# A change to a kernel

A Trainium2 kernel in raw Bass. Each change is traced through the code before it is run; then its result is given, and at the end why.

## The inputs

The reference program's inputs, by name, type and shape:

~~~text
x: float32 [4, 256, 128]
cond_1024: float32 [4, 128]
L0_cond_W_mod: float32 [128, 768]
L0_cond_b_mod: float32 [768]
L0_cond_W_qkv: float32 [128, 3072]
L0_cond_W_out: float32 [1024, 128]
L0_cond_b_out: float32 [128]
L0_cond_W1: float32 [128, 512]
L0_cond_b1: float32 [512]
L0_cond_W2: float32 [512, 128]
L0_cond_b2: float32 [128]
L1_cond_w_norm1: float32 [128]
L1_cond_t1_w1: float32 [128, 128]
L1_cond_t1_b1: float32 [128]
L1_cond_t1_w2: float32 [128, 256]
L1_cond_t1_b2: float32 [256]
L1_cond_w_norm2: float32 [128]
L1_cond_t2_w1: float32 [128, 128]
L1_cond_t2_b1: float32 [128]
L1_cond_t2_w2: float32 [128, 256]
L1_cond_t2_b2: float32 [256]
L1_cond_wq: float32 [128, 128]
L1_cond_bq: float32 [128]
L1_cond_wk: float32 [128, 128]
L1_cond_bk: float32 [128]
L1_cond_wv: float32 [128, 128]
L1_cond_bv: float32 [128]
L1_cond_wo: float32 [128, 128]
L1_cond_bo: float32 [128]
L1_cond_w_gate: float32 [128, 512]
L1_cond_w_up: float32 [128, 512]
L1_cond_w_down: float32 [512, 128]
L2_cond_wi: float32 [128, 128]
L2_cond_ni: float32 [128]
L2_cond_wf: float32 [128, 128]
L2_cond_nf: float32 [128]
L2_cond_wg: float32 [128, 128]
L2_cond_ng: float32 [128]
L2_cond_wo: float32 [128, 128]
L2_cond_no_: float32 [128]
L2_cond_gn: float32 [128]
L2_cond_wm1: float32 [1024, 128]
L2_cond_nm1: float32 [128]
L2_cond_wm2: float32 [128, 512]
L2_cond_nm2: float32 [512]
L2_cond_wa0: float32 [128, 128]
L2_cond_na0: float32 [128]
L2_cond_wa1: float32 [1152, 128]
L2_cond_na1: float32 [128]
L2_cond_wa2: float32 [128, 576]
L2_cond_na2: float32 [576]
L2_cond_wa3: float32 [768, 128]
L2_cond_ba3: float32 [768]
L2_cond_na3: float32 [128]
L2_cond_wr: float32 [768]
L2_cond_wa4: float32 [768, 768]
L2_cond_ba4: float32 [768]
L2_cond_na4: float32 [768]
L3_cond_norm_g: float32 [128]
L3_cond_norm_b: float32 [128]
L3_cond_Wq: float32 [128, 128]
L3_cond_bq: float32 [128]
L3_cond_Wk: float32 [128, 128]
L3_cond_bk: float32 [128]
L3_cond_Wv: float32 [128, 128]
L3_cond_bv: float32 [128]
L3_cond_emb_W: float32 [128, 256]
L3_cond_emb_b: float32 [256]
L3_cond_sn_g: float32 [128]
L3_cond_sn_b: float32 [128]
L3_cond_out_W: float32 [128, 128]
L3_cond_out_b: float32 [128]
~~~

## The kernel

This version passes the check below. Parts that the changes do not touch are left out, as marked.

~~~python
import concourse.bass as bass
import numpy as np
from concourse import mybir
from contextlib import ExitStack
F32 = mybir.dt.float32
BF16 = mybir.dt.bfloat16
F32R = mybir.dt.float32r
ALU = mybir.AluOpType
ACT = mybir.ActivationFunctionType
AX = mybir.AxisListType.X
P = 128
NB, SEQ = 4, 256
QT = SEQ // P
TT_ = NB * QT
TOK = NB * SEQ
H = 16
DH0, DH1 = 64, 8
INNER = H * DH0
FF = 512
# ... lines 20 to 23 left out
def columns(sizes):
    at, n = {}, 0
    for name, size in sizes:
        at[name] = (n, n + size)
        n += size
    return at, n
W0, W0N = columns([("mod", 768), ("qkv", 3 * INNER), ("out", INNER), ("w1", FF), ("w2", FF)])
# ... lines 31 to 35 left out
COL, COLN = columns([("c", NB), ("b_mod", 6), ("b1", 4), ("t1b1", 1), ("t1b2", 2), ("t2b1", 1), ("t2b2", 2),
                     ("wn1", 1), ("wn2", 1), ("embb", 2), ("ng", 1), ("nb", 1), ("sng", 1), ("snb", 1), ("bk3", 1)])
ROW, ROWN = columns([("gates", 2 * P), ("b_out", P), ("b2", P), ("bqkv1", 3 * P), ("bo1", P), ("ni", P),
# ... lines 39 to 45 left out
TABLES = [("cos", QT * 2 * DH1), ("sin", QT * 2 * DH1), ("ident", P), ("blocks", P),
          ("sel", NB * P), ("inv_n", 11)]
def cond_seq_kernel(nc, x, w0, w1, w2, wa2, w3, col, row, adr, tab, out):
    ctx = ExitStack()
    with ctx:
        sems = {}
        def S(name):
            if name not in sems:
                sems[name] = ctx.enter_context(nc.semaphore(name))
            return sems[name]
        def sb(name, shape, dt=F32):
            return ctx.enter_context(nc.sbuf_tensor(name, shape, dt))
        w0s, w1s, w3s = sb("w0s", [P, W0N]), sb("w1s", [P, W1N]), sb("w3s", [P, W3N])
        w2s = sb("w2s", [P, W2N])
        wa2s = sb("wa2s", [AC, 6 * P])
        cols, rows = sb("cols", [P, COLN]), sb("rows", [P, ROWN])
        adrs = sb("adrs", [NB, ADRN])
        TAB, TABN = columns(TABLES)
        tabs = sb("tabs", [P, TABN])
        ident = tabs[:, slice(*TAB["ident"])]
# ... lines 66 to 68 left out
        def part(t, at, name, a=0, b=None):
            s, e = at[name]
            return t[:, s + a:(e if b is None else s + b)]
        xs = sb("xs", [P, TT_, P])
        xn = sb("xn", [P, TT_, P])
        tab_ = sb("tab_", [P, 2 * TT_, P])
        ta, tb = tab_[:, 0:TT_, :], tab_[:, TT_:2 * TT_, :]
        xT = sb("xT", [P, TOK])
        big = sb("big", [P, 4 * TOK])
        bns = sb("bns", [P, TT_, 6])
        mv = sb("mv", [P, TT_, 2])
        rstd = sb("rstd", [P, TT_])
        gates = sb("gates", [P, NB, 2, P])
# ... lines 82 to 86 left out
        silu_rep = big[:, 0:NB * P].rearrange("p (b d) -> p b d", b=NB)
        def views(area, *named):
            found, n = [], 0
            for shape in named:
                size = int(np.prod(shape))
                v = area[:, n:n + size]
                if len(shape) > 1:
                    names = "abc"[:len(shape)]
                    v = v.rearrange(f"p ({' '.join(names)}) -> p {' '.join(names)}",
                                    **{k: d for k, d in zip(names, shape)})
# ... lines 97 to 102 stand in the diff
        wsum = sb("wsum", [P, len(QUANT)])
        wclip = sb("wclip", [P, len(QUANT)])
        wscale = sb("wscale", [P, len(QUANT)])
        a4s = sb("a4s", [NB, 8])
        a4T = sb("a4T", [P, 6, NB], BF16)
        qmx = xn[:, 0, :]
        km = sb("km", [P, NB])
        ks = sb("ks", [P, NB])
        def placed(name, shape, dt=F32):
            return ctx_area.enter_context(nc.sbuf_tensor(name, shape, dt))
        with ExitStack() as ctx_area:
            qaT = placed("qaT", [P, 4, TOK], F32R)
            kaT = placed("kaT", [P, 4, TOK], F32R)
            kaM = placed("kaM", [P, H, SEQ], F32R)
            vpad = placed("vpad", [P, TOK + 96])
        vtm = vpad[:, 0:TOK].rearrange("p (t d) -> p t d", d=P)
        LAYER1_END = 8 * TOK + H * SEQ + TOK + 96
        AREA = H * SEQ + 8 * SEQ + QT * INNER + 3 * QT * SEQ + 2 * QT * SEQ + QT * INNER + 8 * SEQ
# ... lines 121 to 128 stand in the diff
        u3 = u3.rearrange("p h (j t d) -> p h j t d", j=3, t=4)
        hidn, = views(area[:, U_AT:], (TT_, FF))
        JUNK_AT = U_AT + TT_ * FF
        junk, qi, qiT, hq, hqT = views(areab[:, 2 * JUNK_AT:], (2, FF), (3, TT_, P), (3, TOK), (QT, FF), (2, 4, P))
        CTX_AT = JUNK_AT + (2 * FF + 2 * 3 * TOK + QT * FF + 2 * 4 * P) // 2
        ctx3, = views(area[:, CTX_AT:], (NB, P))
# ... lines 135 to 141 stand in the diff
        qka = big[:, :].rearrange("p (s i t d) -> p s i t d", s=2, i=2, t=QT)
        junk1, = views(tb[:, 4:8, :].rearrange("p t d -> p (t d)").bitcast(BF16), (2, FF))
        aT1 = [big[:, 3584:4096], xT[:, 512:1024]]
        a4 = big[0:NB, 0:3 * 2 * ADA].rearrange("p (a n) -> p a n", a=3)
        params = adrs[:, 0:OUT6]
        w2q = w0s[:, :].bitcast(BF16)[:, 0:W2N]
        wa2q = w0s[0:AC, :].bitcast(BF16)[:, W2N:W2N + 6 * P]
        bank = [ctx.enter_context(nc.psum_tensor(f"bank{i}", [P, 512], F32)) for i in range(8)]
        bankb = [b[:, :].bitcast(BF16) for b in bank]
        block = ctx.enter_context(nc.Block())
        def row_bc(r, n):
            return r.unsqueeze(1).to_broadcast([r.shape[0], n, r.shape[1]])
# ... lines 154 to 181 left out
        WEAVE = {"wa0": 2, "wa1": 12, "wa2": 25, "wa3": 35, "wr": 47, "wa4": 49}
        OUT_STEP = 61
        USE, TOP, WORTH, SCALE, CLIP, TURN, TAKE, PRODUCT, RESULT = 1, 2, 3, 4, 5, 6, 7, 8, 9
        NH = NB * H
# ... lines 186 to 192 stand in the diff
            t = qka[:, b % 2, i].rearrange("p t (h r d) -> p (t h) r d", r=4, d=DH1)
            t = t[:, :, low::2, :] if i == 0 else t[:, :, 2 * low:2 * low + 2, :]
            return t.bitcast(dt) if dt is not F32 else t
        def masked_key(n):
            r, g, at = 32 * (n % 4), n % H // 4, n // H * SEQ
            return kaM[r:r + 32, n % H, :], kaT[r:r + 32, g, at:at + SEQ]
# ... lines 199 to 211 left out
        def _(sp):
            sp.dma_start(cols[:, :], col).then_inc(S("col_in"), 16)
            sp.dma_start(xs[:, :, :], x.rearrange("(t p) d -> p t d", p=P)).then_inc(S("x_in"), 16)
            sp.dma_start(part(w0s, W0, "mod"), w0[:, 0:768]).then_inc(S("wmod_in"), 16)
            sp.dma_start(tabs[:, :], tab).then_inc(S("tab_in"), 16)
            for i in range(3):
                lo, hi = 768 + i * INNER, 768 + (i + 1) * INNER
                sp.dma_start(w0s[:, lo:hi], w0[:, lo:hi]).then_inc(S(("wq0_in", "wk0_in", "wv0_in")[i]), 16)
            sp.dma_start(rows[:, :], row[0, :].partition_broadcast(P)).then_inc(S("row_in"), 16)
            sp.dma_start(w0s[:, 768 + 3 * INNER:W0N], w0[:, 768 + 3 * INNER:W0N]).then_inc(S("w0_in"), 16)
# ... lines 222 to 226 left out
            for half in range(2):
                sp.wait_ge(S("result"), half + 1)
                sp.dma_start(out[half * 512:(half + 1) * 512, :].rearrange("(t p) d -> p t d", p=P),
                             ta[:, half * 4:half * 4 + 4, :]).then_inc(S("out_stored"), 16)
            sp.wait_ge(S("out_stored"), 32)
        @block.gpsimd
# ... lines 233 to 245 stand in the diff
                n, (eps, width) = dev_index(tag), DEVIATIONS[tag]
                for half in which:
                    r = dev2[:, n, 4 * half:4 * half + 4]
                    if tag in STATS:
                        pool.wait_ge(S("stats"), nth(STATS, tag, half))
                        pool.tensor_scalar(r, mv[:, 4 * half:4 * half + 4, 1], eps, None, ALU.add
                                           ).then_inc(S("variance"), 1)
                    else:
                        pool.wait_ge(S("squared"), nth(SQUARED, tag, half))
                        pool.tensor_scalar(r, sq[:, n, 4 * half:4 * half + 4], 1.0 / width, eps, ALU.mult,
# ... lines 256 to 261 left out
            def whole_weights(name, lo=0, hi=None):
                j = QI[name]
                r = AC if name == "wa2" else P
                src = wa2s[:, :] if name == "wa2" else part(w2s, W2, name)
                dst = wa2q[:, :] if name == "wa2" else part(w2q, W2, name)
                src, dst = src[:, lo:hi], dst[:, lo:hi]
                pool.tensor_scalar(src, src, wscale[0:r, j:j + 1], MAGIC, ALU.mult, ALU.add).then_inc(S("wq_step"), 1)
                pool.wait_ge(S("wq_step"), steps[0] + 1)
                pool.tensor_scalar(src, src, MAGIC, 1.0, ALU.subtract, ALU.min).then_inc(S("wq_step"), 1)
# ... lines 271 to 296 left out
            for tag in list(DEVIATIONS)[2:]:
                if tag != "hh":
                    deviation(tag)
                else:
                    for t in range(TT_):
                        pool.wait_ge(S("m2_h"), t + 1)
                        pool.tensor_tensor(hidn[:, t, :], big[:, t * FF:(t + 1) * FF], part(rows, ROW, "nm2"),
                                           ALU.mult).then_inc(S("m2_hn"), 1)
# ... lines 305 to 307 left out
        def _(act):
            def acti(o, i, f, **kw):
                return nc.scalar.activation(o, i, f, **kw)
            act.wait_ge(S("col_in"), 16)
            acti(silu_c[:, :], part(cols, COL, "c"), ACT.Silu).then_inc(S("silu_c"), 1)
            def modulated(tag, half, scale, bias, f=ACT.Identity):
                act.wait_ge(S("normed_T"), nth(NORMS, tag, half))
                for b in (2 * half, 2 * half + 1):
                    acti(xT[:, b * SEQ:(b + 1) * SEQ], bank[6 + half][:, (b % 2) * SEQ:(b % 2 + 1) * SEQ],
                         f, scale=scale(b), bias=bias(b)).then_inc(S("xT"), 1)
            def squares(tag, half, src, into):
# ... lines 319 to 321 left out
                for t in half_of(half):
                    m = acti(into[:, half, (t % 4) * P:(t % 4 + 1) * P], src(t), ACT.Square,
                             accum_out=sq[:, n, t:t + 1])
                m.then_inc(S("squared"), 1)
            def core_exp(A, n, slot, half, gslot, hg, g=None):
                act.wait_ge(S(A.tag + "_max"), n + 1)
                act.wait_ge(S(A.tag + "_T"), n + 1)
                if g is not None:
                    act.wait_ge(S(A.tag + "_norm"), g + 1)
                for q in range(QT):
                    e = acti(A.prob[:, slot, q, :], bank[half][:, q * SEQ:(q + 1) * SEQ], ACT.Exp,
                             bias=nmax[:, half, q:q + 1], accum_out=rsum[:, gslot, q, hg:hg + 1])
                e.then_inc(S(A.tag + "_exp"), 1)
# ... lines 335 to 369 stand in the diff
                    r = AC if name == "wa2" else P
                    src = wa2s[:, :] if name == "wa2" else part(w2s, W2, name)
                    done = wsums[0]
                    if done:
                        act.wait_ge(S("wsum"), done)
                    acti(into[0:r, 0:src.shape[1]], src, ACT.Abs, accum_out=wsum[0:r, j:j + 1]).then_inc(S("wsum"), 1)
                    wsums[0] += 1
# ... lines 377 to 382 stand in the diff
                acti(hid1[:, i, :], bank[3][:, 4 * i:4 * i + 4], ACT.Silu,
                     bias=part(cols, COL, ("t1b1", "t2b1")[i])).then_inc(S("hid1"), 1)
            weight_sums(("wa1", "wa3"), big[:, :].bitcast(BF16))
            act.wait_ge(S("wsum"), wsums[0])
            for half in range(2):
                modulated("n0b", half, lambda b: mod0[:, 4, b:b + 1], lambda b: mod0[:, 3, b:b + 1])
            for u in range(8):
                act.wait_ge(S("m0_hmm"), u + 1)
                j, half = u % 4, u // 4
                acti(big[:, j * TOK + half * 512:j * TOK + half * 512 + 512], bank[u][:, :], ACT.Gelu,
                     bias=part(cols, COL, "b1", j, j + 1)).then_inc(S("m0_h"), 1)
# ... lines 394 to 404 left out
            def high_parts(b):
                for i, x_ in enumerate((ta, tb)):
                    if b >= 2:
                        act.wait_ge(S("a1_part"), 4 * (b - 2) + 2 * (i + 1))
                    acti(hi_of(b, i), x_[:, b * QT:(b + 1) * QT, :].rearrange("p t (h d) -> p (t h) d", d=DH1)
                         .unsqueeze(2).to_broadcast([P, QT * H, 2, DH1]), ACT.Copy).then_inc(S("a1_hi"), 1)
# ... lines 411 to 420 left out
            acti(SRC["wa0"], SRC["wa0"], ACT.Silu).then_inc(S("silu_row"), 1)
            act.sem_inc(S("a1_exp"), 2)
            def ada_square(name):
                n, width = list(ADA_DEVIATIONS).index(name), ADA_DEVIATIONS[name]
                acti(a4[:, 1, 0:width], SRC[name], ACT.Square, accum_out=a4s[:, 2:3]).then_inc(S("ada_square"), 1)
# ... lines 426 to 431 left out
            def weave(i):
                if i == WEAVE["wa2"] - 1:
                    act.wait_ge(S("ada_piece"), ada_pieces("wa2"))
                    acti(a4[:, 0, 0:ADA], a4[:, 2, 0:ADA], ACT.Silu).then_inc(S("silu_row"), 1)
# ... lines 436 to 451 left out
            def take_outputs(half):
                act.wait_ge(S("a1_aTmm"), half + 1)
                acti(aT1[half], bank[6][:, :], ACT.Copy).then_inc(S("a1_aT"), 1)
# ... lines 455 to 457 left out
            for n in range(NH):
# ... lines 459 to 461 left out
                if n + H < NH:
                    dst, src = masked_key(n + H)
                    acti(dst, src, ACT.Copy).then_inc(S("a1_kM"), 1)
# ... lines 465 to 483 left out
            def turned(k):
                name, half = WHOLE[k]
                act.wait_ge(S("whole_T"), k + 1)
                acti(qiT[:, PLACE[name], half * 512:half * 512 + 512], bankb[6 + k % 2][:, 0:512],
                     ACT.Copy).then_inc(S("whole_Ts"), 1)
# ... lines 489 to 533 left out
            def hidden_squares(t):
# ... lines 535 to 537 left out
                m = acti(junk[:, t % 2, :], big[:, t * FF:(t + 1) * FF], ACT.Square,
                         accum_out=sq[:, dev_index("hh"), t:t + 1])
                m.then_inc(S("m2_square"), 1)
                if t % 4 == 3:
                    act.wait_ge(S("m2_square"), t + 1)
                    act.sem_inc(S("squared"), 1)
            def hidden_turned(t):
                act.wait_ge(S("m2_hqT"), t + 1)
                acti(hqT[:, t % 2, :, :], bankb[t % 2][:, 0:512], ACT.Copy).then_inc(S("m2_hqTs"), 1)
            act.wait_ge(S("squared"), 2 * len(SQUARED) - 2)
            for t in range(2 * TT_):
                if t < TT_:
                    act.wait_ge(S("m2_mm"), t + 1)
                    acti(big[:, t * FF:(t + 1) * FF], bank[2 * (t % 2) + 2][:, :], ACT.Silu,
                         scale=am2[:, t // 4, 0, t % 4:t % 4 + 1]).then_inc(S("m2_silu"), 1)
# ... lines 553 to 563 left out
            for half in range(2):
                act.wait_ge(S("l3_kmm"), half + 1)
                acti(fT[:, half * 512:half * 512 + 512], bank[half][:, :], ACT.Identity,
                     bias=part(cols, COL, "bk3")).then_inc(S("l3_k"), 1)
            for b in range(NB):
                act.wait_ge(S("l3_kmax"), b // 2 + 1)
                acti(fT[:, b * SEQ:(b + 1) * SEQ], fT[:, b * SEQ:(b + 1) * SEQ], ACT.Exp, bias=km[:, b:b + 1],
                     accum_out=ks[:, b:b + 1]).then_inc(S("l3_kexp"), 1)
            def exp_queries(half):
                act.wait_ge(S("l3_qsub"), half + 1)
                h4 = slice(4 * half, 4 * half + 4)
                acti(ta[:, h4, :], ta[:, h4, :], ACT.Exp).then_inc(S("l3_qexp"), 1)
            exp_queries(0)
            for half in range(2):
                act.wait_ge(S("l3_kT"), half + 1)
                acti(tb[:, 4 * half:4 * half + 4, :], two(half), ACT.Copy).then_inc(S("l3_kt"), 1)
            exp_queries(1)
            for half in range(2):
                act.wait_ge(S("l3_qT"), half + 1)
                acti(xT[:, half * 512:half * 512 + 512], bank[3 + half][:, :], ACT.Copy).then_inc(S("l3_q"), 1)
                act.wait_ge(S("l3_y"), half + 1)
                acti(ta[:, 4 * half:4 * half + 4, :], two(half), ACT.Copy).then_inc(S("l3_ys"), 1)
# ... lines 586 to 588 left out
        def _(pe):
            mm = nc.tensor.matmul
# ... lines 591 to 612 left out
            def scores(A, n, half, queries, keys):
                pe.wait_ge(S(A.tag + "_exp"), n + 1)
                for q in range(QT):
                    m = mm(bank[half][:, q * SEQ:(q + 1) * SEQ], queries(q), keys, start=True, stop=True)
                m.then_inc(S(A.tag + "_S"), 1)
            def turn(A, n, slot, half):
                pe.wait_ge(S(A.tag + "_exp"), n + 3)
                pe.wait_ge(S(A.tag + "_pT"), n + 1)
                for k in range(QT):
                    for q in range(QT):
                        m = nc.tensor.transpose(bank[2 + half][:, k * SEQ + q * P:k * SEQ + (q + 1) * P],
                                                A.prob[:, slot, q, k * P:(k + 1) * P], ident)
                m.then_inc(S(A.tag + "_T"), 1)
            def values(A, n, half, gslot, hg, v, g=None):
                pe.wait_ge(S(A.tag + "_pT"), n + 3)
                if g is not None:
                    pe.wait_ge(S(A.tag + "_norm"), g + 1)
                for q in range(QT):
                    o = q * SEQ + hg * A.dh
                    for k in range(QT):
                        m = mm(bank[4 + gslot][:, o:o + v(k).shape[1]], A.pT[:, half, k, q * P:(q + 1) * P], v(k),
# ... lines 634 to 723 stand in the diff
                       start=True, stop=True)
            m.then_inc(S("t_mm"), 1)
            pe.wait_ge(S("hid1"), 2)
            for i in range(2):
                for half in range(2):
                    m = mm(bank[4][:, 8 * i + 4 * half:8 * i + 4 * half + 4],
                           part(w1s, W1, ("t1w2", "t2w2")[i], half * P, (half + 1) * P), hid1[:, i, :],
                           start=True, stop=True)
            pe.wait_ge(S("w3_in"), 16)
            for half in range(2):
# ... lines 734 to 740 stand in the diff
                pe.wait_ge(S(ready[0]), ready[1])
                for t in half_of(half):
                    for j in range(4):
                        m = mm(two(to)[:, t % 4, :], big[:, j * TOK + t * P:j * TOK + (t + 1) * P],
                               part(w, at, name, j * P, (j + 1) * P), start=(j == 0), stop=(j == 3))
                m.then_inc(S(tag), 1)
            for u in range(8):
                j, half = u % 4, u // 4
                pe.wait_ge(S("xT"), NB + (4 if u >= 4 else 2))
# ... lines 750 to 757 left out
            pe.sem_inc(S("a1_T"), 3)
            pe.sem_inc(S("a1_PV"), 2)
            normed_T("n1a", 0)
            for t in range(TT_):
                if t % QT == 0:
                    pe.wait_ge(S("xT"), 2 * NB + t // QT + 1)
# ... lines 764 to 773 left out
            mm(bank[4][:, 0:len(QUANT)], ones[:, :], wsum[:, :], start=True, stop=True).then_inc(S("wsum_mm"), 1)
# ... lines 775 to 811 left out
            def turn_outputs(half):
                pe.wait_ge(S("a1_norm"), 2 + 8 * (half + 1))
                for t in half_of(half):
                    m = nc.tensor.transpose(two(6)[:, t % 4, :], att1[:, t, :], ident)
                m.then_inc(S("a1_aTmm"), 1)
# ... lines 817 to 822 left out
            for i in range(NH + 3):
                if i < NH:
                    g, at = i % H // 4, i // H * SEQ
                    if i < H:
                        pe.wait_ge(S("a1_kM0"), i + 1)
                    else:
                        pe.wait_ge(S("a1_kM"), i - H + 1)
# ... lines 830 to 856 left out
            for u in range(16):
                half, j, up = u // 8, (u % 8) // 2, u % 2
                if u in (0, 8):
                    pe.wait_ge(S("xT"), 3 * NB + 2 * half + 2)
# ... lines 861 to 990 left out
        def _(dve):
            V = nc.vector
            chain = [0]
            def link(ins):
                chain[0] = chain[0] + 1
                ins.then_inc(S("dve_step"), 1)
                dve.wait_ge(S("dve_step"), chain[0])
            def tt(o, a, b, op=ALU.mult):
                return V.tensor_tensor(o, a, b, op)
            def ts(o, a, s1, s2, op0, op1=ALU.bypass):
                return V.tensor_scalar(o, a, s1, s2, op0, op1) if s2 is not None else V.tensor_scalar(o, a, s1, None, op0)
# ... lines 1002 to 1056 left out
            def worths(tag, half, at, n, weight, step):
# ... lines 1058 to 1065 left out
                V.scalar_tensor_tensor(a, a, 1.0 / 127.0, wclip[:, QI[weight]:QI[weight] + n].unsqueeze(2)
                                       .to_broadcast([P, n, 4]), ALU.mult, ALU.mult).then_inc(S("l2_scale"), 1)
# ... lines 1068 to 1073 left out
            def residual(half, src, at, j, ready, n):
# ... lines 1075 to 1080 left out
                tt(xs[:, h4, :], xs[:, h4, :], ta[:, h4, :], ALU.add).then_inc(S("x_ready"), 1)
            V.memset(wsum[:, :], 0.0).then_inc(S("wsum_zero"), 1)
            dve.wait_ge(S("silu_c"), 1)
            V.tensor_copy(silu_rep[:, :, :], silu_c[:, :].unsqueeze(2).to_broadcast([P, NB, P])).then_inc(S("silu_rep"), 1)
# ... lines 1085 to 1091 left out
            ts(rstd[:, :], mv[:, :, 1], 1e-5, None, ALU.add).then_inc(S("n0a_stats"), 1)
# ... lines 1093 to 1098 left out
            V.tensor_copy(identb[:, :], ident).then_inc(S("identb"), 1)
# ... lines 1100 to 1102 left out
            ts(mod0[:, 1:5:3, :], mod0[:, 1:5:3, :], 1.0, None, ALU.add).then_inc(S("mod0"), 1)
# ... lines 1104 to 1110 left out
            def top(A, n, half):
                dve.wait_ge(S(A.tag + "_S"), n + 1)
                V.tensor_reduce(nmax[:, half, :], bank[half][:, :].rearrange("p (q k) -> p q k", q=QT), AX,
                                ALU.max, negate=True).then_inc(S(A.tag + "_max"), 1)
            def take(A, n, half):
                dve.wait_ge(S(A.tag + "_T"), n + 4)
                dve.wait_ge(S(A.tag + "_PV"), n + 1)
                V.tensor_copy(A.pT[:, half, :, :].rearrange("p k q -> p (k q)"),
                              bank[2 + half][:, :]).then_inc(S(A.tag + "_pT"), 1)
            def normalise(A, g, n, gslot, dst):
                dve.wait_ge(S(A.tag + "_PV"), n + 3)
                V.reciprocal(rrec[:, :, :], rsum[:, gslot, :, :]).then_inc(S(A.tag + "_rrec"), 1)
                dve.wait_ge(S(A.tag + "_rrec"), g + 1)
                w = 4 * A.dh
                for q in range(QT):
                    m = tt(dst(q).rearrange("p (h d) -> p h d", d=A.dh),
# ... lines 1127 to 1175 stand in the diff
            link(tt(ada1[:, 0:2, :], bank[4][:, 0:8].rearrange("p (j b) -> p j b", b=NB),
                    part(cols, COL, "t1b2").unsqueeze(2).to_broadcast([P, 2, NB]), ALU.add))
            link(tt(ada1[:, 2:4, :], bank[4][:, 8:16].rearrange("p (j b) -> p j b", b=NB),
                    part(cols, COL, "t2b2").unsqueeze(2).to_broadcast([P, 2, NB]), ALU.add))
            for i, w in ((0, "wn1"), (2, "wn2")):
                link(ts(ada1[:, i, :], ada1[:, i, :], 1.0, part(cols, COL, w), ALU.add, ALU.mult))
            link(tt(emb3[:, :, :], bank[4][:, 16:24].rearrange("p (j b) -> p j b", b=NB),
                    part(cols, COL, "embb").unsqueeze(2).to_broadcast([P, 2, NB]), ALU.add))
            link(ts(emb3[:, 0, :], emb3[:, 0, :], 1.0, None, ALU.add))
            link(V.scalar_tensor_tensor(emb3[:, 1, :], emb3[:, 0, :], part(cols, COL, "snb"), emb3[:, 1, :],
                                        ALU.mult, ALU.add))
            ts(emb3[:, 0, :], emb3[:, 0, :], part(cols, COL, "sng"), None, ALU.mult).then_inc(S("ada_cols"), 1)
            def mlp_out(half):
# ... lines 1189 to 1194 left out
                tt(xs[:, h4, :], xs[:, h4, :], ta[:, h4, :], ALU.add).then_inc(S("x_ready"), 1)
# ... lines 1196 to 1198 left out
            for s in ("a1_pT", "a1_norm"):
                dve.sem_inc(S(s), 2)
# ... lines 1201 to 1233 left out
            V.reciprocal(wscale[:, :], wclip[:, :]).then_inc(S("wscale"), 1)
            dve.wait_ge(S("a1_taken"), 4 * NB)
            dve.wait_ge(S("kaM_zero"), 2)
            def first_key(n):
                dst, src = masked_key(n)
                V.tensor_copy(dst, src).then_inc(S("a1_kM0"), 1)
# ... lines 1240 to 1247 left out
            def weave(i):
                for n, name in enumerate(ADA_NAMES):
# ... lines 1250 to 1256 left out
                    if s == USE:
# ... lines 1258 to 1260 left out
                        V.scalar_tensor_tensor(row, SRC[name], a4s[:, 2:3], part(adrs, ADR, "na" + name[2]),
                                               ALU.mult, ALU.mult).then_inc(S("ada_row"), 1)
# ... lines 1263 to 1269 left out
                    if s == SCALE:
                        dve.wait_ge(S("ada_worth"), n + 1)
                        ts(row, row, a4s[:, 4:5], MAGIC, ALU.mult, ALU.add).then_inc(S("ada_row"), 1)
                    if s == CLIP:
                        dve.wait_ge(S("ada_row"), 3 * n + 2)
                        ts(row, row, MAGIC + 127.0, MAGIC - 128.0, ALU.min, ALU.max).then_inc(S("ada_row"), 1)
                    if s == TAKE:
                        dve.wait_ge(S("ada_qT"), n + 1)
                        ts(a4T[0:r, 0:chs, :], bank[6][0:r, 0:4 * chs].rearrange("p (c b) -> p c b", b=NB), MAGIC, None,
                           ALU.subtract).then_inc(S("ada_qTs"), 1)
# ... lines 1280 to 1288 left out
                if i == WEAVE["wr"] + USE:
                    dve.wait_ge(S("ada_rstd"), 5)
                    V.scalar_tensor_tensor(SRC["wa4"], SRC["wr"], a4s[:, 2:3], part(adrs, ADR, "wr"), ALU.mult,
                                           ALU.mult).then_inc(S("ada_src"), 1)
                    dve.wait_ge(S("ada_src"), 3)
            def attention_out(half):
# ... lines 1295 to 1297 left out
                tt(xs[:, h4, :], xs[:, h4, :], xn[:, h4, :], ALU.add).then_inc(S("x_ready"), 1)
# ... lines 1299 to 1446 left out
            for half in range(2):
                dve.wait_ge(S("l3_k"), half + 1)
                V.tensor_reduce(km[:, 2 * half:2 * half + 2],
                                fT[:, half * 512:half * 512 + 512].rearrange("p (b t) -> p b t", b=2), AX, ALU.max,
                                negate=True).then_inc(S("l3_kmax"), 1)
# ... lines 1452 to 1456 left out
            for half in range(2):
                hs = heads_of(half)
                for t in half_of(half):
                    dve.wait_ge(S("l3_qv"), t // 2 * 2 + 2)
                    src = bank[2 + t // 2][:, (t % 2) * 2 * P:(t % 2 + 1) * 2 * P]
# ... lines 1462 to 1491 left out
def shape_tables():
    at, n = columns(TABLES)
# ... lines 1494 to 1500 left out
    scale = np.float32(DH1) ** np.float32(-0.5)
# ... lines 1502 to 1514 left out
def kernel(**inputs):
# ... lines 1516 to 1535 left out
    rows = np.concatenate([bm[2 * P:3 * P], bm[5 * P:], L(0, "b_out"), L(0, "b2"), L(1, "bq"), L(1, "bk"),
# ... lines 1537 to 1549 left out
~~~

## The check

Each version is built for the chip and then run in the instruction-level simulator with its race detector on. The run must end, and the outputs must be finite and agree with the reference within bounds. A version can fail by a data race, a semaphore race, a deadlock, NaN or inf, wrong values, a read of memory that it has not written, or a refusal by the build. The simulator fills memory that was never written with NaN and refuses most reads of bytes that still belong to an earlier tile.

## Change 1, to the kernel above

~~~diff
--- before.py
+++ after.py
@@ -97,6 +97,7 @@
                 found.append(v)
                 n += size
             return found
+        nmax0, rsum0, rrec0 = sb("nmax0", [P, 4, QT]), sb("rsum0", [P, 4, QT]), sb("rrec0", [P, 4, QT])
         nmax = sb("nmax", [P, 2, QT])
         rsum = sb("rsum", [P, 2, QT, 4])
         rrec = sb("rrec", [P, QT, 4])
@@ -121,8 +122,12 @@
         area = sb("area", [P, AREA])
         areab = area[:, :].bitcast(BF16)
         qk, turned = views(area[:, LAYER1_END:], (2, 2 * P), (2 * P,))
-        kTm, qT, vs, prob, pT, att, aT = views(
-            area[:, :], (H, SEQ), (8, SEQ), (QT, INNER), (3, QT, SEQ), (2, QT, SEQ), (QT, INNER), (8, SEQ))
+        qT, kT, vs, pT = views(area[:, :], (2, 8 * SEQ), (2, 8 * SEQ), (2, QT * INNER), (4, QT * SEQ))
+        prob, aT = views(big[:, :], (4, QT * SEQ), (8 * SEQ,))
+        qT, kT = (v.rearrange("p s (c k) -> p s c k", c=8) for v in (qT, kT))
+        vs = vs.rearrange("p s (k d) -> p s k d", k=QT)
+        pT, prob = (v.rearrange("p s (k q) -> p s k q", k=QT) for v in (pT, prob))
+        aT = aT.rearrange("p (c q) -> p c q", c=8)
         par, fT, fTm = views(area[:, :], (NB, OUT6), (TOK,), (TT_, P))
         U_AT = NB * OUT6 + TOK + TT_ * P
         u3, = views(area[:, U_AT:], (2, 3 * 4 * P))
@@ -135,7 +140,7 @@
         NORMS_AT = CTX_AT + NB * P
         dev2, sq, top2, am2, qs = views(area[:, NORMS_AT:], (11, TT_), (11, TT_), (2, 12), (2, 12), (2, 12))
         top2, am2, qs = (v.rearrange("p h (j t) -> p h j t", j=3) for v in (top2, am2, qs))
-        xTb, yb, xf = tb[:, 0:QT, :].rearrange("p a b -> p (a b)"), tb[:, 4:4 + QT, :], tb[:, 6:6 + QT, :]
+        yb = tb[:, 4:4 + QT, :]
         att1 = xn
         pT1 = xT[:, :].rearrange("p (s k q) -> p s k q", s=2, k=QT)
         prob1 = tab_[:, 0:12, :].rearrange("p (s q a) d -> p s q (a d)", s=3, q=QT)
@@ -186,7 +191,24 @@
         class Core:
             def __init__(self, tag, dh, prob, pT):
                 self.tag, self.dh, self.prob, self.pT = tag, dh, prob, pT
-        A0, A1 = Core("a0", DH0, prob, pT), Core("a1", DH1, prob1, pT1)
+        A1 = Core("a1", DH1, prob1, pT1)
+        PAIRS = NB * H // 2
+        UNITS = 12
+        UNIT_STEP = [(0, 1), (2, 3), (), (4, 5), (6, 7), (8, 9), (10,), (11,)]
+        def unit_bank(i):
+            return 4 + i % 4 if i < 8 else 7
+        def unit_taken(i):
+            b, j = i // UNITS, i % UNITS
+            if j < 4:
+                return "a0_qv", 8 * b + j + 1
+            if j < 8:
+                return "a0_k", 4 * b + j - 3
+            return "a0_qv", 8 * b + j - 3
+        def step_units(s):
+            b, j = s // 8 + 1, s % 8
+            if s < 8:
+                return [8 + 2 * s, 9 + 2 * s]
+            return [b * UNITS + u for u in UNIT_STEP[j]] if b < NB else []
         def ada_pieces(name):
             return sum(len(splits(ADA_SHAPE[n][2])) for n in ADA_NAMES[:ADA_NAMES.index(name)])
         def parts_of(b, i, low, dt):
@@ -233,13 +255,23 @@
         def _(pool):
             pool.memset(halves[:, :], -0.5).then_inc(S("const"), 1)
             pool.memset(ones[:, :], 1.0).then_inc(S("const"), 1)
-            pool.memset(kTm[:, :, :], 0.0).then_inc(S("kTm_zero"), 1)
             pool.wait_ge(S("const"), 2)
             pool.wait_ge(S("n0a_stats"), 1)
             pool.tensor_tensor(rstd[:, :], rstd[:, :], halves[:, 0:TT_], ALU.pow).then_inc(S("n0a_rstd"), 1)
-            with pool.Fori(0, NB) as b:
+            def normalised(p):
+                pool.wait_ge(S("a0_rec"), p + 1)
+                for n in (2 * p, 2 * p + 1):
+                    pool.tensor_tensor(prob[:, n % 4], prob[:, n % 4],
+                                       rrec0[:, n % 4, :].unsqueeze(2).to_broadcast([P, QT, SEQ]), ALU.mult
+                                       ).then_inc(S("a0_nrm"), 1)
+            def batch_rstd(b):
                 pool.wait_ge(S("a0_variance"), b + 1)
                 pool.tensor_tensor(rstd[:, 0:QT], rstd[:, 0:QT], halves[:, 0:QT], ALU.pow).then_inc(S("a0_rstd"), 1)
+            for p in range(PAIRS):
+                normalised(p)
+                if p % 8 == 2 and p > 8:
+                    batch_rstd(p // 8 - 1)
+            batch_rstd(NB - 1)
             pool.memset(vpad[:, TOK:], 0.0).then_inc(S("kaM_zero"), 1)
             pool.memset(kaM[:, :, :].bitcast(F32), 0.0).then_inc(S("kaM_zero"), 1)
             def deviation(tag, which=(0, 1)):
@@ -335,35 +367,43 @@
             act.wait_ge(S("mod0"), 1)
             for half in range(2):
                 modulated("n0a", half, lambda b: mod0[:, 1, b:b + 1], lambda b: mod0[:, 0, b:b + 1])
-            act.sem_inc(S("a0_exp"), 2)
-            act.wait_ge(S("xT"), NB)
-            act.wait_ge(S("kTm_zero"), 1)
-            with act.Fori(0, NB) as b:
-                acti(xTb[:, :], xT[:, bass.ds(b * SEQ, SEQ)], ACT.Copy).then_inc(S("a0_xTb"), 1)
-                for u in range(4):
-                    act.wait_ge(S("a0_qmm"), b * 4 + u + 1)
-                    acti(qT[:, 2 * u:2 * u + 2, :], bank[6 + u % 2][:, :], ACT.Copy,
-                         scale=float(DH0) ** -0.5).then_inc(S("a0_q"), 1)
-                for u in range(4):
-                    act.wait_ge(S("a0_kmm"), b * 4 + u + 1)
-                    acti(kTm[64:P, 4 * u + 1:4 * u + 4:2, :], bank[6 + u % 2][64:P, :].rearrange("p (c k) -> p c k", c=2),
-                         ACT.Copy).then_inc(S("a0_k_odd"), 1)
-                def take_values(u):
-                    act.wait_ge(S("a0_vmm"), b * 4 + u + 1)
-                    acti(vs[:, u // 2, (u % 2) * 512:(u % 2 + 1) * 512], bank[6 + u % 2][:, :],
-                         ACT.Copy).then_inc(S("a0_v"), 1)
-                def take_turned(u):
-                    act.wait_ge(S("a0_aTmm"), b * 4 + u + 1)
-                    acti(aT[:, 2 * u:2 * u + 2, :], bank[6 + u % 2][:, :], ACT.Copy).then_inc(S("a0_aT"), 1)
-                for h in range(H):
-                    core_exp(A0, b * H + h, h % 3, h % 2, (h // 4) % 2, h % 4, b * 4 + h // 4 if h % 4 == 0 else None)
-                    if h < 2:
-                        take_values(2 * h)
-                        take_values(2 * h + 1)
-                    if h in (10, 14):
-                        take_turned((h - 10) // 4)
-                for u in (2, 3):
-                    take_turned(u)
+            def take_unit(i):
+                b, j = i // UNITS, i % UNITS
+                act.wait_ge(S("a0_unit"), i + 1)
+                src = bank[unit_bank(i)][:, :]
+                if j < 4:
+                    acti(qT[:, b % 2, 2 * j:2 * j + 2, :], src.rearrange("p (c q) -> p c q", c=2), ACT.Copy,
+                         scale=float(DH0) ** -0.5).then_inc(S("a0_qv"), 1)
+                elif j >= 8:
+                    u = j - 8
+                    acti(vs[:, b % 2, u // 2, u % 2 * 512:(u % 2 + 1) * 512], src, ACT.Copy).then_inc(S("a0_qv"), 1)
+            def exponents(n):
+                act.wait_ge(S("a0_max"), n + 1)
+                if n >= 4:
+                    act.wait_ge(S("a0_T"), n - 3)
+                for q in range(QT):
+                    e = acti(prob[:, n % 4, q, :], bank[n % 4][:, q * SEQ:(q + 1) * SEQ], ACT.Exp,
+                             bias=nmax0[:, n % 4, q:q + 1], accum_out=rsum0[:, n % 4, q:q + 1])
+                e.then_inc(S("a0_exp"), 1)
+            def take_outputs0(p):
+                act.wait_ge(S("a0_PV"), p + 1)
+                acti(aT[:, p % 8, :], bank[6][:, 0:SEQ], ACT.Copy).then_inc(S("a0_aT"), 1)
+            for u in range(4):
+                take_unit(u)
+            for s in range(PAIRS + 2):
+                units = step_units(s)
+                for i in units[0:1]:
+                    take_unit(i)
+                if s < PAIRS:
+                    exponents(2 * s)
+                for i in units[1:2]:
+                    take_unit(i)
+                if s < PAIRS:
+                    exponents(2 * s + 1)
+                for i in units[2:]:
+                    take_unit(i)
+                if s >= 2:
+                    take_outputs0(s - 2)
             def weight_sums(names, into):
                 for name in names:
                     j = QI[name]
@@ -377,6 +417,7 @@
             wsums = [0]
             act.wait_ge(S("w2_in"), 32)
             act.wait_ge(S("wsum_zero"), 1)
+            act.wait_ge(S("a0_ymm"), NB)
             weight_sums(("wa4",), big[:, :].bitcast(BF16))
             act.wait_ge(S("t_mm"), 1)
             for i in range(2):
@@ -634,90 +675,98 @@
                                start=(k == 0), stop=(k == QT - 1))
                 m.then_inc(S(A.tag + "_PV"), 1)
             pe.wait_ge(S("identb"), 1)
-            pe.sem_inc(S("a0_T"), 3)
-            pe.sem_inc(S("a0_PV"), 2)
-            with pe.Fori(0, NB) as b:
-                pe.wait_ge(S("a0_xTb"), b + 1)
-                pe.wait_ge(S("wq0_in"), 16)
-                for u in range(4):
-                    if u >= 2:
-                        pe.wait_ge(S("a0_q"), b * 4 + u - 1)
+            def unit(i):
+                b, j = i // UNITS, i % UNITS
+                if i < 8:
+                    pe.wait_ge(S("xT"), (1, 1, 2, 4)[i % 4])
+                else:
+                    pe.wait_ge(S("xT"), b + 1)
+                if i >= 4:
+                    pe.wait_ge(S(unit_taken(i - 4 if i < 8 else i - 1)[0]), unit_taken(i - 4 if i < 8 else i - 1)[1])
+                if j == 4 and b >= 2:
+                    pe.wait_ge(S("a0_y"), b - 1)
+                to, rhs = bank[unit_bank(i)], xT[:, b * SEQ:(b + 1) * SEQ]
+                if j < 8:
+                    pe.wait_ge(S("wq0_in" if j < 4 else "wk0_in"), 16)
                     for cc in range(2):
-                        c = 2 * u + cc
-                        m = mm(bank[6 + u % 2][:, cc * SEQ:(cc + 1) * SEQ], part(w0s, W0, "qkv", c * P, (c + 1) * P),
-                               xTb[:, :], start=True, stop=True)
-                    m.then_inc(S("a0_qmm"), 1)
-                pe.wait_ge(S("wk0_in"), 16)
-                for u in range(4):
-                    if u < 2:
-                        pe.wait_ge(S("a0_q"), b * 4 + u + 3)
-                    else:
-                        pe.wait_ge(S("a0_k"), b * 4 + u - 1)
-                        pe.wait_ge(S("a0_k_odd"), b * 4 + u - 1)
-                    for cc in range(2):
-                        c = 2 * u + cc
-                        m = mm(bank[6 + u % 2][:, cc * SEQ:(cc + 1) * SEQ],
-                               part(w0s, W0, "qkv", INNER + c * P, INNER + (c + 1) * P), xTb[:, :],
+                        at = (j // 4) * INNER + (2 * (j % 4) + cc) * P
+                        m = mm(to[:, cc * SEQ:(cc + 1) * SEQ], part(w0s, W0, "qkv", at, at + P), rhs,
                                start=True, stop=True)
-                    m.then_inc(S("a0_kmm"), 1)
-                def head_scores(i):
-                    scores(A0, b * H + i, i % 2, lambda q: qT[:, i // 2, q * P:(q + 1) * P], kTm[:, i, :])
-                pe.wait_ge(S("a0_k"), b * 4 + 1)
-                pe.wait_ge(S("a0_k_odd"), b * 4 + 1)
-                for i in range(2):
-                    pe.wait_ge(S("a0_y"), b * 2 + i + 1)
-                    head_scores(i)
-                pe.wait_ge(S("wv0_in"), 16)
-                for u in range(4):
-                    if u < 2:
-                        pe.wait_ge(S("a0_k"), b * 4 + u + 3)
-                        pe.wait_ge(S("a0_k_odd"), b * 4 + u + 3)
-                    else:
-                        pe.wait_ge(S("a0_v"), b * 4 + u - 1)
-                    m = mm(bank[6 + u % 2][:, :], xTb[:, (u // 2) * P:(u // 2 + 1) * P],
-                           part(w0s, W0, "qkv", 2 * INNER + (u % 2) * 512, 2 * INNER + (u % 2 + 1) * 512),
+                else:
+                    pe.wait_ge(S("wv0_in"), 16)
+                    u = j - 8
+                    m = mm(to[:, :], xT[:, b * SEQ + u // 2 * P:b * SEQ + (u // 2 + 1) * P],
+                           part(w0s, W0, "qkv", 2 * INNER + u % 2 * 512, 2 * INNER + (u % 2 + 1) * 512),
                            start=True, stop=True)
-                    m.then_inc(S("a0_vmm"), 1)
-                def turn_outputs(u):
-                    if u < 2:
-                        pe.wait_ge(S("a0_v"), b * 4 + u + 3)
-                    else:
-                        pe.wait_ge(S("a0_aT"), b * 4 + u - 1)
-                    pe.wait_ge(S("a0_norm"), b * 4 + u + 3)
-                    for cc in range(2):
-                        for q in range(QT):
-                            m = nc.tensor.transpose(bank[6 + u % 2][:, cc * SEQ + q * P:cc * SEQ + (q + 1) * P],
-                                                    att[:, q, (2 * u + cc) * P:(2 * u + cc + 1) * P], ident)
-                    m.then_inc(S("a0_aTmm"), 1)
-                for i in range(2, H + 3):
-                    if i < H:
-                        head_scores(i)
-                    if 2 <= i < H + 2:
-                        h = i - 2
-                        turn(A0, b * H + h, h % 3, h % 2)
-                    if i >= 3:
-                        h = i - 3
-                        if i == 3:
-                            pe.wait_ge(S("a0_v"), b * 4 + 4)
-                        values(A0, b * H + h, h % 2, (h // 4) % 2, h % 4, lambda k: vs[:, k, h * DH0:(h + 1) * DH0],
-                               b * 4 + h // 4 if h % 4 == 0 else None)
-                    if i in (9, 13, 17):
-                        turn_outputs((i - 9) // 4)
-                def result(units):
+                m.then_inc(S("a0_unit"), 1)
+            def pair_scores(p):
+                b, c = p // 8, p % 8
+                pe.wait_ge(S("a0_qv"), 8 * b + c // 2 + 1)
+                pe.wait_ge(S("a0_k"), 4 * b + c // 2 + 1)
+                if p >= 2:
+                    pe.wait_ge(S("a0_exp"), 2 * p - 2)
+                for q in range(QT):
+                    for a in range(2):
+                        r = slice(a * DH0, (a + 1) * DH0)
+                        m = mm(bank[(2 * p + a) % 4][:, q * SEQ:(q + 1) * SEQ], qT[r, b % 2, c, q * P:(q + 1) * P],
+                               kT[r, b % 2, c, :], start=True, stop=True)
+                        if q == QT - 1:
+                            m.then_inc(S("a0_S"), 1)
+            def turn0(n):
+                pe.wait_ge(S("a0_nrm"), n + 1)
+                if n < 4:
+                    pe.wait_ge(S("a0_k"), 4)
+                if n >= 2:
+                    pe.wait_ge(S("a0_pT"), n - 1)
+                for k in range(QT):
                     for q in range(QT):
-                        for c in range(2 * units[0], 2 * units[-1] + 2):
-                            m = mm(bank[q][:, 0:P], aT[:, c, q * P:(q + 1) * P],
-                                   part(w0s, W0, "out", c * P, (c + 1) * P), start=(c == 0), stop=(c == 7))
-                        if 3 in units:
-                            m.then_inc(S("a0_ymm"), 1)
+                        m = nc.tensor.transpose(bank[4 + n % 2][:, k * SEQ + q * P:k * SEQ + (q + 1) * P],
+                                                prob[:, n % 4, q, k * P:(k + 1) * P], ident)
+                m.then_inc(S("a0_T"), 1)
+            def pair_values(p):
+                b, c = p // 8, p % 8
+                pe.wait_ge(S("a0_pT"), 2 * p + 2)
+                pe.wait_ge(S("a0_qv"), 8 * b + 8)
+                if p >= 1:
+                    pe.wait_ge(S("a0_aT"), p)
+                for k in range(QT):
+                    for a in range(2):
+                        n = 2 * p + a
+                        m = mm(bank[6][a * DH0:(a + 1) * DH0, 0:SEQ], vs[:, b % 2, k, (2 * c + a) * DH0:(2 * c + a + 1) * DH0],
+                               pT[:, n % 4, k, :], start=(k == 0), stop=(k == QT - 1))
+                m.then_inc(S("a0_PV"), 1)
+            def result(b):
                 pe.wait_ge(S("w0_in"), 16)
-                pe.wait_ge(S("a0_aT"), b * 4 + 2)
-                result((0, 1))
-                turn_outputs(3)
-                pe.wait_ge(S("a0_aT"), b * 4 + 3)
-                result((2,))
-                pe.wait_ge(S("a0_aT"), b * 4 + 4)
-                result((3,))
+                pe.wait_ge(S("a0_aT"), 8 * b + 8)
+                if b:
+                    pe.wait_ge(S("a0_y"), b)
+                before = min((b + 2) * UNITS + 3, NB * UNITS - 1)
+                pe.wait_ge(S(unit_taken(before)[0]), unit_taken(before)[1])
+                for q in range(QT):
+                    for c in range(8):
+                        m = mm(bank[7][:, q * P:(q + 1) * P], aT[:, c, q * P:(q + 1) * P],
+                               part(w0s, W0, "out", c * P, (c + 1) * P), start=(c == 0), stop=(c == 7))
+                m.then_inc(S("a0_ymm"), 1)
+            for i in range(8):
+                unit(i)
+            for s in range(PAIRS + 3):
+                units = step_units(s)
+                if s < PAIRS:
+                    pair_scores(s)
+                for i in units[0:1]:
+                    unit(i)
+                if 1 <= s <= PAIRS:
+                    turn0(2 * s - 2)
+                for i in units[1:2]:
+                    unit(i)
+                if 1 <= s <= PAIRS:
+                    turn0(2 * s - 1)
+                for i in units[2:]:
+                    unit(i)
+                if s % 8 == 2 and s > 8:
+                    result(s // 8 - 1)
+                if 2 <= s < PAIRS + 2:
+                    pair_values(s - 2)
             pe.wait_ge(S("w1_in"), 16)
             for i in range(2):
                 m = mm(bank[3][:, 4 * i:4 * i + 4], part(w1s, W1, ("t1w1", "t2w1")[i]), part(cols, COL, "c"),
@@ -734,7 +783,7 @@
                 m = mm(bank[4][:, 16 + 4 * half:20 + 4 * half], part(w3s, W3, "emb", half * P, (half + 1) * P),
                        silu_c[:, :], start=True, stop=True)
             m.then_inc(S("cond_mm"), 1)
-            pe.wait_ge(S("a0_y"), 2 + NB * QT)
+            pe.wait_ge(S("a0_y"), NB)
             normed_T("n0b", 0)
             normed_T("n0b", 1)
             def down_half(tag, w, at, name, half, to, ready):
@@ -1127,49 +1176,73 @@
                            bank[4 + gslot][:, q * SEQ:q * SEQ + w].rearrange("p (h d) -> p h d", d=A.dh),
                            rrec[:, q, :].unsqueeze(2).to_broadcast([P, 4, A.dh]))
                 m.then_inc(S(A.tag + "_norm"), 1)
-            for s in ("a0_pT", "a0_norm", "a0_y"):
-                dve.sem_inc(S(s), 2)
-            dve.wait_ge(S("kTm_zero"), 1)
-            with dve.Fori(0, NB) as b:
-                for u in range(4):
-                    dve.wait_ge(S("a0_kmm"), b * 4 + u + 1)
-                    src = bank[6 + u % 2][:, :].rearrange("p (c k) -> p c k", c=2)
-                    V.tensor_copy(kTm[0:64, 4 * u:4 * u + 3:2, :], src[0:64, :, :]).then_inc(S("a0_k"), 1)
-                for i in range(H + 4):
-                    if i < H:
-                        top(A0, b * H + i, i % 2)
-                    if 2 <= i < H + 2:
-                        take(A0, b * H + i - 2, i % 2)
-                    if i >= 4 and i % 4 == 3:
-                        g = i // 4 - 1
-                        normalise(A0, b * 4 + g, b * H + 4 * g + 3, g % 2,
-                                  lambda q: att[:, q, g * 4 * DH0:(g + 1) * 4 * DH0])
+            def take_keys(i):
+                b, j = i // UNITS, i % UNITS
+                if 4 <= j < 8:
+                    dve.wait_ge(S("a0_unit"), i + 1)
+                    V.tensor_copy(kT[:, b % 2, 2 * (j - 4):2 * (j - 4) + 2, :].rearrange("p c k -> p (c k)"),
+                                  bank[unit_bank(i)][:, :]).then_inc(S("a0_k"), 1)
+            def top0(n):
+                dve.wait_ge(S("a0_S"), n + 1)
+                V.tensor_reduce(nmax0[:, n % 4, :], bank[n % 4][:, :].rearrange("p (q k) -> p q k", q=QT), AX,
+                                ALU.max, negate=True).then_inc(S("a0_max"), 1)
+            def take0(n):
+                dve.wait_ge(S("a0_T"), n + 1)
+                if n >= 4:
+                    dve.wait_ge(S("a0_PV"), n // 2 - 1)
+                V.tensor_copy(pT[:, n % 4].rearrange("p k q -> p (k q)"), bank[4 + n % 2][:, :]).then_inc(S("a0_pT"), 1)
+            def worth0(p):
+                dve.wait_ge(S("a0_exp"), 2 * p + 2)
+                if p >= 2:
+                    dve.wait_ge(S("a0_nrm"), 2 * p - 2)
+                at = 2 * p % 4
+                V.reciprocal(rrec0[:, at:at + 2, :], rsum0[:, at:at + 2, :]).then_inc(S("a0_rec"), 1)
+            def batch_out(b):
+                dve.wait_ge(S("a0_ymm"), b + 1)
+                tt(yb[:, :, :], bank[7][:, 0:QT * P].rearrange("p (q d) -> p q d", q=QT),
+                   row_bc(part(rows, ROW, "b_out"), QT), ALU.add).then_inc(S("a0_y"), 1)
+                dve.wait_ge(S("a0_y"), b + 1)
+                link(tt(yb[:, :, :], yb[:, :, :], row_bc(gates[:, b, 0, :], QT)))
+                xb = xs[:, b * QT:(b + 1) * QT, :]
+                link(tt(xb, xb, yb[:, :, :], ALU.add))
                 for q in range(QT):
-                    dve.wait_ge(S("a0_ymm"), b * 2 + q + 1)
-                    tt(yb[:, q, :], bank[q][:, 0:P], part(rows, ROW, "b_out"), ALU.add).then_inc(S("a0_y"), 1)
-                dve.wait_ge(S("a0_y"), b * 2 + 4)
-                tt(yb[:, :, :], yb[:, :, :], gates[:, bass.ds(b, 1), 0, :].to_broadcast([P, QT, P])).then_inc(S("a0_gated"), 1)
-                dve.wait_ge(S("a0_gated"), b + 1)
-                xb = xs[:, bass.ds(b * QT, QT), :]
-                tt(xf[:, :, :], xb, yb[:, :, :], ALU.add).then_inc(S("a0_x"), 1)
-                def x_tile(t, q):
-                    return t[:, bass.ds(b * QT + q, 1), :]
-                dve.wait_ge(S("a0_x"), b + 1)
-                tt(x_tile(xs, 0), x_tile(xs, 0), yb[:, 0:1, :], ALU.add)
-                for q in range(QT):
-                    m = V.bn_stats(bns[:, q, :], xf[:, q, :])
-                m.then_inc(S("a0_bn"), 1)
-                dve.wait_ge(S("a0_bn"), b + 1)
-                tt(x_tile(xs, 1), x_tile(xs, 1), yb[:, 1:2, :], ALU.add)
+                    m = V.bn_stats(bns[:, q, :], xs[:, b * QT + q, :])
+                link(m)
                 for q in range(QT):
                     m = V.bn_aggr(mv[:, q, :], bns[:, q, :])
-                m.then_inc(S("a0_stats"), 1)
-                dve.wait_ge(S("a0_stats"), b + 1)
+                link(m)
                 ts(rstd[:, 0:QT], mv[:, 0:QT, 1], 1e-5, None, ALU.add).then_inc(S("a0_variance"), 1)
+            def batch_normed(b):
                 dve.wait_ge(S("a0_rstd"), b + 1)
                 for q in range(QT):
-                    m = ts(x_tile(xn, q), xf[:, q:q + 1, :], mv[:, q, 0:1], rstd[:, q:q + 1], ALU.subtract, ALU.mult)
+                    t = b * QT + q
+                    m = ts(xn[:, t, :], xs[:, t, :], mv[:, q, 0:1], rstd[:, q:q + 1], ALU.subtract, ALU.mult)
                 m.then_inc(S("a0_normed"), 1)
+            for i in range(4, 8):
+                take_keys(i)
+            for s in range(PAIRS + 3):
+                units = step_units(s)
+                if s < PAIRS:
+                    top0(2 * s)
+                for i in units[0:1]:
+                    take_keys(i)
+                if s < PAIRS:
+                    top0(2 * s + 1)
+                if 1 <= s <= PAIRS:
+                    take0(2 * s - 2)
+                for i in units[1:2]:
+                    take_keys(i)
+                if 1 <= s <= PAIRS:
+                    take0(2 * s - 1)
+                for i in units[2:]:
+                    take_keys(i)
+                if s < PAIRS:
+                    worth0(s)
+                if s % 8 == 2 and s > 8:
+                    batch_out(s // 8 - 1)
+                if s % 8 == 3 and s > 8:
+                    batch_normed(s // 8 - 1)
+            batch_normed(NB - 1)
             dve.wait_ge(S("a0_normed"), NB)
             dve.sem_inc(S("normed"), 2)
             dve.wait_ge(S("cond_mm"), 1)
~~~

### Trace

**1. Hunks.**
- SBUF: `nmax0`, `rsum0`, `rrec0` added, [P,4,2] each.
- Views: `area` now holds `qT`, `kT`, `vs`, `pT`; `big` holds `prob`, `aT`. `kTm`, `att`, `xTb`, `xf` go.
- Helpers `unit_bank`, `unit_taken`, `step_units`; A0 goes.
- Pool: `kTm` memset goes; `normalised(p)` scales `prob`; `batch_rstd` replaces Fori.
- ACT: `take_unit`, `exponents`, `take_outputs0`; new wait on `a0_ymm` before `weight_sums`.
- PE: units into banks 4-7, scores into 0-3, transposes into 4/5, values into 6, result into 7; then `a0_y` wait of NB.
- DVE: `take_keys`, `top0`, `take0`, `worth0`, `batch_out`, `batch_normed`.

**2. Space and shapes.** `area`: 4096+4096+4096+2048 = 14336 floats, against AREA = 4096+2048+2048+1536+1024+2048+2048 = 14848. `big`: 2048+2048 = 4096 = 4*TOK. The new tensors add 96 bytes per partition. `prob` is [P,4,2,256], `pT` the same, `aT` [P,8,256], `vs` [P,2,2,1024]. All indices used stay inside.

**3. Unit start.** Is bank 6 or 7 overwritten while ACT still reads the first norm's output? `(1, 1, 2, 4)[i % 4]` makes unit 2 (bank 6) wait for xT 2 and unit 3 (bank 7) for xT 4, which are the last reads of `bank[6 + half]`. Units 4-7 wait for `unit_taken(0..3)` = `a0_qv` 1..4. Unit 8 (bank 7) waits for `unit_taken(7)` = `a0_k` 4, unit 9 for `a0_qv` 5, unit 12 for `a0_qv` 8, unit 13 for 9. ACT emits `a0_qv` in this same order. Banks 4 and 5 may have held conditioning sums earlier; those lines are left out, and units 0/1 wait only for xT 1, which follows `mod0`. Nothing printed shows a conflict.

**4. Score pairs.** `qT[r, ...]` and `kT[r, ...]` both start at partition 0 or 64, so the two heads are row tiles. The Trainium skill's tensor engine page allows such row groups, and its PSUM page forbids different row tiles in one bank together. Bank `(2 * p + a) % 4` gives 0/1 for p=0 and 2/3 for p=1, so the tiles always differ in bank. Reuse: p=2 waits for `a0_exp` 2, p=31 for 60; heads 58 and 59, the banks' last users, are then read. DVE's maximum precedes that exp. First use waits for `a0_k` 1, behind DVE's earlier work.

**5. Softmax buffers.** Head n=4 overwrites `prob` slot 0: ACT waits for `a0_T` 1, so transpose 0 is done, hence also Pool's product and DVE's reciprocal of `rsum0`. `nmax0` slot 0 rewritten by `top0(4)`: it waits for `a0_S` 5, behind `a0_exp` 2. `rrec0`: `worth0(2)` waits for `a0_nrm` 2, both products of pair 0. `normalised(p)` reads what ACT wrote: `a0_rec` p+1 follows `a0_exp` 2p+2. Pool touches only SBUF. The in-place product uses identical access patterns.

**6. Transposes and values.** `turn0(0)` writes bank 4, held before by units 0 and 4; `a0_k` 4 covers both. `turn0(2)` waits for `a0_pT` 1. `take0(4)` rewrites `pT` slot 0 after `a0_PV` 1. `pair_values(0)` writes bank 6, whose unit 6 was taken (`a0_k` 4 waited already); each next pair waits for `a0_aT` p. Do the two interleaved groups in bank 6 clear each other? One covers partitions 0-63, the other 64-127, and per the PSUM page `start` clears only the quadrants written. No harm. Result rows are (2c+a)*64+d = c*128 + partition, matching `w_out` chunk c.

**7. Slot reuse across batches.** Batch 2's units 24,25 come at s=8 into `qT` slot 0. ACT's copy waits for `a0_unit` 25, issued after `pair_scores(7)`, and matmuls complete in order. Keys come at s=11. Values come at s=13, while `pair_values(7)` was at s=9. Batch 3: q at s=16 against scores 15 at s=15; values at s=21 against pair 15 at s=17. `aT` slot 0: `take_outputs0(8)` needs `a0_PV` 9, and at s=10 PE issues `result(0)` before `pair_values(8)`. The order holds.

**8. Bank 7.** `result(0)` at s=10: before = min(27,47) = 27, j=3, `a0_qv` 20, the last unit issued (s=9). Unit 28 (j=4, b=2) at s=11 waits for `a0_y` 1. `result(1)` at s=18: 39 gives `a0_qv` 28; unit 40 waits for `a0_y` 2. `result(2)` at s=26 and `result(3)` at s=34: 47 gives `a0_qv` 32, with `a0_y` 2 and 3. The q groups there run one after the other, so a later start does not damage a finished sum.

**9. Deadlock, first, middle and last trips.**
- s=0: scores 0, unit 8, unit 9 after ACT's copy 8; `worth0(0)` waits for exp 2, which ACT gives after unit 9.
- s=1: `turn0(0)` needs nrm 1 from that reciprocal; unit 11 follows; exp 4 follows; `worth0(1)` closes.
- s=10: `turn0(19)` needs nrm 20, from `worth0(9)` at s=9. `result(0)` needs aT 8, given by ACT at s=9. DVE's `batch_out(0)` waits for ymm 1 after its takes. Pool's `batch_rstd(0)` stands after `normalised(10)`, which needs `worth0(10)`, placed before `batch_out(0)`.
- s=11: `take0(20)` needs nrm 21, already given; `batch_normed(0)` gets rstd 1.
- End: `pair_values(31)` and `take_outputs0(31)` at s=33, `result(3)` and `batch_out(3)` at s=34, the last value of range(35). Pool's last `batch_rstd(3)` precedes DVE's final `batch_normed(3)`. No cycle.

**10. DVE chain.** In `batch_out`, `yb` is read after `a0_y` b+1; gate, add, statistics and aggregate are each closed by `link`. `xs` is updated before `bn_stats` reads it, and `batch_normed` subtracts from this same `xs`. `row_bc` gives [P,2,P]. `rstd` goes through Pool by `a0_variance` and `a0_rstd`. `batch_out(1)` at s=18 rewrites `mv` and `rstd` after `batch_normed(0)` at s=11, behind many links and waits.

**11. Aliases afterwards.** `weight_sums` writes `big` after `a0_ymm` 4, so `aT` and `prob` are finished. Earlier `silu_rep` in `big` is read by PE before the scores. Pool's memsets of `kaM` and `vpad` overlap `vs` and `pT`; `a0_variance` 4 follows ymm 4. Later `bank[3]` follows nrm 64, `bank[4]` follows pT 64, bank 6 follows aT 32, bank 7 follows `a0_y` 4.

**12. Removed names.** Every printed wait on `kTm_zero`, `a0_xTb`, `a0_norm` goes with its increment. Remaining uses in left-out lines cannot be seen.

**13. Forecast.** No fault follows from the printed lines. The riskiest access is ACT's `aT` slot rewrite at s=10 against `result(0)`, closed by `act.wait_ge(S("a0_PV"), p + 1)` with PE's in-order completion. What remains open is the unseen earlier use of banks 4 and 5. A pass is expected.

Verdict before the run: it passes the check (chance of passing: 81 in 100).

### Result

The version passed the check. It also gave the right result on a Trainium2 chip.

## Why change 1 passed

A near version failed with a data race:

~~~text
RaceCondition: Single-core race (core 0)
READ(big) without proper synchronization with prior op WRITE(big) which is Activation instruction #198, but this READ is only synchronized with Activation instructions through #197.
Prior Instruction I-798 : ACT Activation wait:S[wsum_zero]>=1 out=[dt.bfloat16@big_set:[[8192, 128], [1, 4608]], dt.float32@wsum_set+4:[[11, 128], [1, 1]]] in=[dt.float32@w2s_set+2048:[[8704, 128], [1, 4608]], 0, 1, 0] func=ActivationFunctionType.Abs  update:S[wsum]++1
[cut]
~~~

From that version to this one:

~~~diff
--- before.py
+++ after.py
@@ -418,4 +418,5 @@
             act.wait_ge(S("w2_in"), 32)
             act.wait_ge(S("wsum_zero"), 1)
+            act.wait_ge(S("a0_ymm"), NB)
             weight_sums(("wa4",), big[:, :].bitcast(BF16))
             act.wait_ge(S("t_mm"), 1)
~~~

The change puts `prob, aT` into `big`, so PE's output projection reads `aT` there. ACT's `weight_sums(("wa4",), big[:, :].bitcast(BF16))` later uses the same bytes as scratch. Its 4608 bf16 elements cover 2304 floats per partition: all 2048 of `prob` and the next 256, which are `aT` chunk 0.

Before that write, ACT has passed `act.wait_ge(S("a0_PV"), p + 1)` up to 32. This shows that the transposes have read `prob`. It shows nothing about `result(3)`, which PE issues after `pair_values(31)` and which still reads `aT`. PE in turn waits for `a0_aT` 32, which orders it after ACT's copies but not against a later ACT write.

The added `act.wait_ge(S("a0_ymm"), NB)` closes this, because the increment sits on the last matmul of `result`. The near version lacks only that line, and its message names the `Abs` write of 4608 elements into `big` against a READ. The reader's name is cut. The message says that it is ordered after ACT's work through #197 and not after the `Abs`, #198. The last ACT work before `weight_sums` is `take_outputs0(31)`, and `result(3)` waits for that copy through `a0_aT` 32. Its matmuls on chunk 0 read the overwritten floats, and the one added wait, on its own increment, removes the fault.

The deciding rule comes from the code and the message, and the Bass rules ask for it too: a write on one engine needs a semaphore after another engine's read of the same bytes. The old `aT` lay in `area`, out of this scratch's reach.

The trace in hindsight. The forecast was right. Step 11 decided it: "`weight_sums` writes `big` after `a0_ymm` 4, so `aT` and `prob` are finished" is the closure that the near version lacks. Step 13 ranked another `aT` rewrite as the riskiest access; that is a matter of weight.

Rechecked: 14336 against 14848 floats, unit 27 with `a0_qv` 20, unit 39 with 28, unit 47 with 32, and `result(3)` at s=34.

Steps 3 and 12 left left-out lines open: earlier use of banks 4 and 5, and further uses of removed names. The simulator pass settles both for the checker, and the chip run gave the right result.

To carry over. When a change moves live buffers into an area that a later phase uses as scratch, find the last reader of each moved view on every engine, and check that the scratch writer waits for that reader's completion, not merely for the producer of an earlier stage.
